# Tail of the last block: the final product, its low-rank deltas and the output stores split by PSUM bank

A Trainium2 kernel in raw Bass, reviewed for correctness before it was run.

## The reference

~~~python
import numpy as np
import jax
import jax.numpy as jnp
def _softmax(x, axis=-1):
    return jax.nn.softmax(x, axis=axis)
def _gelu(x):
    return jax.nn.gelu(x, approximate=True)
def _silu(x):
    return jax.nn.silu(x)
def _sigmoid(x):
    return jax.nn.sigmoid(x)
def _layernorm(x, axis=-1, eps=1e-05):
    m = jnp.mean(x, axis=axis, keepdims=True)
    v = jnp.var(x, axis=axis, keepdims=True)
    return (x - m) / jnp.sqrt(v + eps)
def _scatter_add(tgt, idx, src, axis=0):
    return tgt.at[idx].add(src)
def _segment_sum(src, seg, n):
    return jax.ops.segment_sum(src, seg, n)
kernel_name = 'mk_adaln_ffn_d1_seqx_r4_cbbf86'
def setup_inputs(seed: int=0):
    np.random.seed(seed)
    _w = jnp.asarray
    def _rec_inputs():
        import jax
        import jax.numpy as jnp
        _rk = jax.random.key(seed)
        x = -7.109e-05 + 0.9999 * jax.random.normal(jax.random.fold_in(_rk, 1), (64, 64, 1024), jnp.float32)
        _lenS = 64 - jax.random.randint(jax.random.fold_in(_rk, 7), (64,), 0, max(1, 64 // 4) + 1, jnp.int32)
        _lenS2 = 64 - jax.random.randint(jax.random.fold_in(_rk, 8), (64,), 0, max(1, 64 // 4) + 1, jnp.int32)
        itok_B_0_15 = jax.random.randint(jax.random.fold_in(_rk, 11), (64,), 0, 16, jnp.int32)
        return (x, itok_B_0_15)
    x, itok_B_0_15 = _rec_inputs()
    def _L0_cond_setup():
        import jax, jax.numpy as jnp
        import numpy as np
        B, C, T = (64, 64, 1024)
        S, D = (16, 64)
        key = jax.random.key(seed)
        k1, k2, k3 = jax.random.split(key, 3)
        x = jax.random.normal(k1, (B, C, T), dtype=jnp.float32)
        condition = jax.random.randint(k2, (B,), 0, S, dtype=jnp.int64)
        bound = float(np.sqrt(6.0 / C))
        weights = jax.random.uniform(k3, (S, C, D), dtype=jnp.float32, minval=-bound, maxval=bound)
        return {'x': x, 'condition': condition, 'weights': weights}
    _L0_cond_all = _L0_cond_setup()
    _L0_cond_in = {k: v for k, v in _L0_cond_all.items() if k in ('weights',)}
    del _L0_cond_all
    def _L0_ffn_setup():
        import jax, jax.numpy as jnp
        import numpy as np
        NUM_EXPERTS = 4
        HIDDEN = 1024
        RANK = 8
        ALPHA = 8.0
        SCALE = ALPHA / RANK
        key = jax.random.key(seed)
        ks = jax.random.split(key, 6)
        B, T, H, E, R = (4, 1024, HIDDEN, NUM_EXPERTS, RANK)
        x = jax.random.normal(ks[0], (B, T, H), dtype=jnp.float32)
        W_up = jax.random.normal(ks[1], (H, H), dtype=jnp.float32) / np.sqrt(H)
        gate_w = jax.random.normal(ks[2], (E, H), dtype=jnp.float32) / np.sqrt(H)
        expert_bias = jnp.zeros((E,), dtype=jnp.float32)
        lora_A = jax.random.normal(ks[3], (E, R, H), dtype=jnp.float32) / np.sqrt(H)
        lora_B = jax.random.normal(ks[4], (E, H, R), dtype=jnp.float32) * 0.01
        return {'x': x, 'W_up': W_up, 'gate_w': gate_w, 'expert_bias': expert_bias, 'lora_A': lora_A, 'lora_B': lora_B}
    _L0_ffn_all = _L0_ffn_setup()
    _L0_ffn_in = {k: v for k, v in _L0_ffn_all.items() if k in ('W_up', 'gate_w', 'expert_bias', 'lora_A', 'lora_B')}
    del _L0_ffn_all
    return {'x': x, 'itok_B_0_15': itok_B_0_15, 'L0_cond_weights': _L0_cond_in['weights'], 'L0_ffn_W_up': _L0_ffn_in['W_up'], 'L0_ffn_gate_w': _L0_ffn_in['gate_w'], 'L0_ffn_expert_bias': _L0_ffn_in['expert_bias'], 'L0_ffn_lora_A': _L0_ffn_in['lora_A'], 'L0_ffn_lora_B': _L0_ffn_in['lora_B']}
def reference(x, itok_B_0_15, L0_cond_weights, L0_ffn_W_up, L0_ffn_gate_w, L0_ffn_expert_bias, L0_ffn_lora_A, L0_ffn_lora_B):
    import jax
    import jax.numpy as jnp
    def _L0_cond_ref(x, condition, weights):
        import jax, jax.numpy as jnp
        import numpy as np
        B, C, T = (64, 64, 1024)
        S, D = (16, 64)
        W = weights[condition]
        return jnp.einsum('bct,bcd->bdt', x, W)
    def _L0_ffn_ref(x, W_up, gate_w, expert_bias, lora_A, lora_B):
        import jax, jax.numpy as jnp
        import numpy as np
        NUM_EXPERTS = 4
        HIDDEN = 1024
        RANK = 8
        ALPHA = 8.0
        SCALE = ALPHA / RANK
        B, T, H = x.shape
        E = gate_w.shape[0]
        x_flat = x.reshape(-1, H)
        logits = x_flat @ gate_w.T + expert_bias
        top1 = jnp.argmax(logits, axis=-1)
        one_hot = jax.nn.one_hot(top1, E, dtype=x_flat.dtype)
        base_out = jnp.einsum('bth,oh->bto', x, W_up)
        z = jnp.einsum('nh,erh->ner', x_flat, lora_A)
        d = jnp.einsum('ner,ehr->neh', z, lora_B) * SCALE
        delta = jnp.einsum('neh,ne->nh', d, one_hot)
        return base_out + delta.reshape(B, T, H)
    x = x + _L0_ffn_ref(_L0_cond_ref(x, itok_B_0_15, L0_cond_weights), L0_ffn_W_up, L0_ffn_gate_w, L0_ffn_expert_bias, L0_ffn_lora_A, L0_ffn_lora_B)
    return x
_drawn_inputs = setup_inputs
def setup_inputs(seed=0):
    import zlib
    import numpy as np
    out = dict(_drawn_inputs(seed))
    spreads = {'L0_ffn_expert_bias': (0.0, 0.1)}
    factors = {}
    for name, (base, spread) in spreads.items():
        noise = np.random.default_rng([zlib.crc32(name.encode()), seed]).standard_normal(out[name].shape)
        drawn = base * np.exp(spread * noise) if base else spread * noise
        out[name] = jnp.asarray(drawn.astype(out[name].dtype))
    for name, factor in factors.items():
        out[name] = (out[name] * factor).astype(out[name].dtype)
    return out
~~~

## The kernel before

This version passed the check below.

Parts that the change does not touch are left out, as marked.

~~~python
import concourse.bass as bass
from concourse import mybir
from contextlib import ExitStack
def adaln_ffn_kernel(
    nc: bass.Bass,
    x: bass.AP,
    cond_index: bass.AP,
    cond_weights: bass.AP,
    w_up: bass.AP,
    gate_w: bass.AP,
    expert_bias: bass.AP,
    lora_a: bass.AP,
    lora_b: bass.AP,
    out: bass.AP,
):
    fp32 = mybir.dt.float32
    fp32r = mybir.dt.float32r
    i32 = mybir.dt.int32
    ALU = mybir.AluOpType
    ACT = mybir.ActivationFunctionType
    AX = mybir.AxisListType
    B, C, T = x.shape
    S, _, D = cond_weights.shape
    O, _ = w_up.shape
    E, R, _ = lora_a.shape
    P = 128
    KC = T // P
    OC = O // P
    KH = KC // 2
    OH = OC // 2
    HALF = T // 2
    ER = E * R
    GC = E + ER
    BANK = 512
    QUARTER = BANK // 2
    BLOCKS = B // 4
    WARM_UP = 62
    ROUTE_STEPS = 7
    assert C == D and 2 * D == P and HALF == BANK and O == T and BLOCKS % 2 == 0
    x_pairs = x.rearrange("(n b) c t -> n (b c) t", b=2)
    cond_rows = cond_weights.rearrange("s c d -> c s d")
    out_pairs = out.rearrange("(n b) c t -> n (b c) t", b=2)
    OPS = ["a11", "a12", "a22", "s1", "s2", "s4", "s3"]
    ROUTED = ["a11", "a12", "s2", "s3"]
    WIDE = BANK + GC
    ctx = ExitStack()
    with ctx:
        def sb(name, shape, dt):
            return ctx.enter_context(nc.sbuf_tensor(name, shape, dt))
        def banks(name, n):
            return ctx.enter_context(nc.psum_tensor(name, [P, n, BANK], fp32))
        def sem(name):
            return ctx.enter_context(nc.semaphore(name))
        w_of, hl = {}, {}
        for op in ("a11", "a12", "s2", "s1", "s4"):
            w_of[op] = sb("w_" + op, [P, 2, KH, WIDE if op in ROUTED else BANK], fp32r)
        cond_hl = sb("cond_hl", [P, S, 2, D], fp32r)
        lora_b_hl = sb("lora_b_hl", [P, O], fp32r)
        ident = sb("ident", [P, P], fp32)
        plus = sb("plus", [P, P], fp32r)
# ... lines 61 to 63 left out
        index_sb = sb("index_sb", [1, B], i32)
        x_sb = sb("x_sb", [P, 4, T], fp32)
        x_hl = sb("x_hl", [P, 2, 2, T], fp32r)
        y_small = sb("y_small", [P, BANK], fp32)
        a11 = sb("a11", [P, BANK], fp32)
        a12 = sb("a12", [P, BANK], fp32)
        a21 = sb("a21", [P, BANK], fp32)
        a22 = sb("a22", [P, BANK], fp32)
        s1_sum = sb("s1_sum", [P, BANK], fp32)
        s2_sum = sb("s2_sum", [P, BANK], fp32)
        for op in ("a11", "a12", "s2", "s1"):
            hl[op] = sb("hl_" + op, [P, 2, KH, P], fp32r)
        partial = sb("partial", [P, GC], fp32)
        scores = sb("scores", [P, GC], fp32)
# ... lines 78 to 84 left out
        w_raw = raw.enter_context(nc.sbuf_tensor("w_raw", [P, OC, T], fp32))
        cond_sb = raw.enter_context(nc.sbuf_tensor("cond_sb", [P, S, D], fp32))
        router_sb = raw.enter_context(nc.sbuf_tensor("router_sb", [GC, T], fp32))
        lora_b_sb = raw.enter_context(nc.sbuf_tensor("lora_b_sb", [P, E, OC, R], fp32))
        raw.enter_context(nc.sbuf_tensor("raw_rest", [P, KH * 2 * GC - OC * ER], fp32))
        lora_b4 = raw.enter_context(nc.sbuf_tensor("lora_b4", [P, OC, 4, ER], fp32))
        raw.close()
        w_of["s3"] = sb("w_s3", [P, 2, KH, WIDE], fp32r)
        w_of["a22"] = sb("w_a22", [P, 2, KH, BANK], fp32r)
        for op in ("s4", "s3", "a22"):
            hl[op] = sb("hl_" + op, [P, 2, KH, P], fp32r)
        bank_x = banks("bank_x", 2)
        bank_y = banks("bank_y", 2)
        bank_b = banks("bank_b", 1)
        bank_c = banks("bank_c", 1)
        y_ps = banks("y_ps", 2)
        chains = [bank_x, bank_y]
        ident_zero = sem("ident_zero")
        ident_done = sem("ident_done")
# ... lines 104 to 113 left out
        x_loaded = [sem(f"x_loaded{s}") for s in range(4)]
        stored = [sem(f"stored{t}") for t in range(2)]
        cond_high = sem("cond_high")
        cond_low = sem("cond_low")
# ... lines 118 to 126 left out
        y_small_out = sem("y_small_out")
        y_summed = sem("y_summed")
        s1_added = sem("s1_added")
        s2_added = sem("s2_added")
        s3_added = sem("s3_added")
        s4_added = sem("s4_added")
        high = {op: sem("high_" + op) for op in OPS}
        low = {op: sem("low_" + op) for op in OPS}
        product_done = {op: sem("product_" + op) for op in OPS}
        p1_out = sem("p1_out")
        u2_out = sem("u2_out")
        u3_out = sem("u3_out")
        p5_out = sem("p5_out")
        route_step = sem("route_step")
        z_turned = sem("z_turned")
        z_ready = sem("z_ready")
        delta11 = sem("delta11")
        delta12 = sem("delta12")
        delta21 = sem("delta21")
        delta22 = sem("delta22")
        c11_out = sem("c11_out")
        c12_out = sem("c12_out")
        c21_out = sem("c21_out")
        c22_out = sem("c22_out")
        block = ctx.enter_context(nc.Block())
        def in_blocks(eng, period):
            with eng.Fori(0, BLOCKS // 2 - 1) as group:
                for n in range(2):
                    period(group * 2 + (n + 1), (n + 1) % 2, False)
            period(BLOCKS - 1, (BLOCKS - 1) % 2, True)
        def wide(ap):
            return ap.rearrange("q (a n) -> q a n", a=2)
        def x_part(par, t, half):
            return x_sb[:, 2 * par + t, half * BANK:(half + 1) * BANK]
        def halves_of(bank):
            return bank[:, :, :].rearrange("q n (g a d) -> q (n g) a d", a=2, d=D)
        FIRST_Y = [(y_ps, y_small), (bank_x, s1_sum), (bank_y, s2_sum), (y_ps, y_small)]
        S3_CUTS = list(range(0, KH * WIDE, BANK)) + [KH * WIDE]
        S3_PARTS = len(S3_CUTS) - 1
        bb, bc, y0, y1 = (bank_b, 0), (bank_c, 0), (y_ps, 0), (y_ps, 1)
        x0, x1, p0, p1 = (bank_x, 0), (bank_x, 1), (bank_y, 0), (bank_y, 1)
        TURNS = [("a11", 0, bc), ("a12", 0, bb), ("s4", 0, p0), ("a11", 1, bc), ("a12", 1, bb), ("s2", 0, y1),
                 ("s1", 0, bb), ("a11", 2, bc), ("s1", 1, bb), ("a11", 3, p1), ("s2", 1, p0), ("s4", 1, y1),
                 ("s4", 2, x1), ("a12", 2, bc), ("gate", 0, x0), ("s1", 2, bb), ("s4", 3, p0), ("lora", 0, y1),
                 ("a12", 3, p1), ("s2", 2, y0), ("s2", 3, bc), ("a22", 0, p0), ("a22", 1, y1), ("a22", 2, y0),
                 ("s1", 3, bc), ("a22", 3, p1), ("s3", 0, bb), ("s3", 1, y1), ("s3", 2, y0), ("s3", 3, y1),
                 ("s3", 4, bb), ("lora", 1, bc)]
        GROUPS = [(op, c) for op, c, _ in TURNS]
        BANK_OF = [bank for _, _, bank in TURNS]
        FREED_BY = []
        for g in range(len(GROUPS)):
            same = [f for f in range(g) if BANK_OF[f] == BANK_OF[g]]
            FREED_BY.append(same[-1] + 1 if same else 0)
        LAST_OF = {op: 1 + max(g for g, (o, _) in enumerate(GROUPS) if o == op) for op, _ in GROUPS}
        AT = {name: g for g, name in enumerate(GROUPS)}
        def turn_bank(g):
            bank, n = BANK_OF[g]
            return bank[:, n, :]
        def turn_target(op, c, part):
            at = c * P + (GC if op in ROUTED and c >= 2 else 0)
            return w_of[op][:, part, :, at:at + P]
        def gate_target(op, part):
            return w_of[op][:, part, :, QUARTER:QUARTER + GC]
        def flat_part(op, part, r):
            return w_of[op][:, part, :, :].rearrange("q k n -> q (k n)")[:, S3_CUTS[r]:S3_CUTS[r + 1]]
        def lora_columns(ap, h):
            return ap.rearrange("q (p j) -> q j p", j=OC)[:, h * OH:(h + 1) * OH, :]
        LOW_ROWS = slice(2 * ER, 4 * ER)
        @block.sync
        def _(sp):
            sp.dma_start(x_sb[:, 0, :], x_pairs[0]).then_inc(x_loaded[0], 16)
            sp.dma_start(cond_sb[C:2 * C, :, :], cond_rows).then_inc(cond_loaded, 16)
            sp.dma_start(index_sb[:, :], cond_index.rearrange("(a n) -> a n", a=1)).then_inc(index_loaded, 16)
            sp.dma_start(x_sb[:, 1, :], x_pairs[1]).then_inc(x_loaded[1], 16)
            for n in range(OC):
                c = n // 2 + OH * (n % 2)
                sp.dma_start(w_raw[:, c, :], w_up[c * P:(c + 1) * P, :]).then_inc(w_up_loaded[c], 16)
            for s in range(2, 4):
                sp.dma_start(x_sb[:, s, :], x_pairs[s]).then_inc(x_loaded[s], 16)
            def store(q, par, t, half):
                sp.dma_start(out_pairs[2 * q + t, :, half * BANK:(half + 1) * BANK], x_part(par, t, half))\
                    .then_inc(stored[t], 16)
            def load(q, par, t):
                sp.dma_start(x_sb[:, 2 * par + t, :], x_pairs[2 * q + 4 + t]).then_inc(x_loaded[2 * par + t], 16)
            def period(q, par, closing):
                sp.wait_ge(c11_out, q + 1)
                store(q, par, 0, 0)
                sp.wait_ge(c12_out, q + 1)
                store(q, par, 0, 1)
                if not closing:
                    sp.wait_ge(stored[0], 32 * q + 32)
                    load(q, par, 0)
                sp.wait_ge(c21_out, q + 1)
                store(q, par, 1, 0)
                sp.wait_ge(c22_out, q + 1)
                store(q, par, 1, 1)
                if not closing:
                    sp.wait_ge(stored[1], 32 * q + 32)
                    load(q, par, 1)
            period(0, 0, False)
            with sp.Fori(0, BLOCKS // 2 - 2) as group:
                for n in range(2):
                    period(group * 2 + (n + 1), (n + 1) % 2, False)
            period(BLOCKS - 3, (BLOCKS - 3) % 2, False)
            period(BLOCKS - 2, (BLOCKS - 2) % 2, True)
            period(BLOCKS - 1, (BLOCKS - 1) % 2, True)
            for t in range(2):
                sp.wait_ge(stored[t], 32 * BLOCKS)
        @block.gpsimd
        def _(pool):
            pool.memset(ident[:, :], 0.0).then_inc(ident_zero, 1)
            pool.memset(bias_sb[:, :], 0.0).then_inc(bias_zero, 1)
            pool.wait_ge(ident_zero, 1)
            pool.affine_select(out=ident[:, :], in_=ident[:, :], compare_op=ALU.not_equal, fill=1.0,
                               base=0, pattern=[[-1, P]], channel_multiplier=1).then_inc(ident_done, 1)
            for e in range(E):
                pool.memset(rank_w[:, e:e + 1], float(E - e)).then_inc(const_done, 1)
            pool.dma_start(router_sb[0:E, :], gate_w).then_inc(router_loaded, 16)
            pool.dma_start(router_sb[E:GC, :], lora_a.rearrange("e r t -> (e r) t")).then_inc(router_loaded, 16)
            pool.dma_start(lora_b_sb[:, :, :, :], lora_b.rearrange("e (p j) r -> p e j r", p=P))\
                .then_inc(lora_b_loaded, 16)
            pool.wait_ge(bias_zero, 1)
            pool.dma_start(bias_sb[:, 0:E], expert_bias.rearrange("(a n) -> a n", a=1).to_broadcast([P, E]))\
                .then_inc(bias_loaded, 16)
            pool.wait_ge(lora_b_loaded, 16)
            for n in range(4):
                pool.tensor_copy(lora_b4[:, :, n, :].rearrange("p j (e r) -> p j e r", e=E),
                                 lora_b_sb[:, :, :, :].rearrange("p e j r -> p j e r")).then_inc(lora_b_copied, 1)
            def add_s1(q):
                pool.wait_ge(y_summed, 4 * q + 4)
                pool.tensor_tensor(s1_sum[:, :], a21[:, :], a22[:, :], ALU.add).then_inc(s1_added, 1)
            def add_s2(q):
                pool.wait_ge(s1_added, q + 1)
# ... lines 260 to 262 left out
            def add_s4(q):
                pool.wait_ge(s2_added, q + 1)
                pool.wait_ge(low["a12"], q + 1)
                pool.tensor_tensor(a12[:, :], a12[:, :], s2_sum[:, :], ALU.subtract).then_inc(s4_added, 1)
            def add_t1_t2(c):
# ... lines 268 to 286 left out
            add_s4(0)
            def period(q, par, closing):
                pool.wait_ge(low["s1"], q)
                add_s1(q)
                pool.wait_ge(low["s2"], q)
                add_s2(q)
                add_s4(q)
# ... lines 294 to 296 left out
        def _(act):
            act.dma_start(cond_sb[0:C, :, :], cond_rows).then_inc(cond_loaded, 16)
            def split_x(q, par, t, used, halves=(0, 1)):
# ... lines 300 to 302 left out
                for b in halves:
                    rows = slice(b * C, (b + 1) * C)
                    act.activation(x_hl[rows, t, b, :], x_sb[rows, 2 * par + t, :], ACT.Copy).then_inc(x_high, 1)
            def move_small_y(q, t, h, bank=y_ps, to=y_small):
                act.wait_ge(y_done, 4 * q + 2 * t + h + 1)
                act.activation(to[:, :].rearrange("q (g d) -> q g d", d=D), halves_of(bank)[:, :, 1, :],
                               ACT.Copy).then_inc(y_small_out, 1)
            def round_operand(op, src, q, used):
                if used:
                    act.wait_ge(product_done[op], q)
                act.activation(hl[op][:, 0, :, :], src[:, :].rearrange("q (k n) -> q k n", n=P), ACT.Copy)\
                   .then_inc(high[op], 1)
            def round_a11(q, used):
# ... lines 316 to 320 left out
            def round_a22(q, used):
                act.wait_ge(y_summed, 4 * q + 4)
                round_operand("a22", a22, q, used)
            def round_s1(q, used):
                act.wait_ge(s1_added, q + 1)
# ... lines 326 to 335 left out
            def split_turned(op, c):
# ... lines 337 to 344 left out
                elif op == "lora":
                    src = bank.rearrange("q (j p) -> q j p", p=P)
                    act.activation(lora_columns(lora_b_hl[:, :], c), src, ACT.Copy).then_inc(turned_high, 1)
                elif op == "s3":
                    dst = flat_part("s3", 0, c)
# ... lines 350 to 353 left out
            def move_z(q, par, t, used):
                act.wait_ge(z_turned, 2 * q + t + 1)
                if used:
                    act.wait_ge(delta22 if t else delta12, q)
                src = chains[1 - par][:, 1, 0:P] if t else bank_c[:, 0, 0:P]
                act.activation(z_t[t][:, :], src, ACT.Copy).then_inc(z_ready, 1)
            split_x(0, 0, 0, False)
            act.wait_ge(cond_loaded, 32)
# ... lines 362 to 419 left out
            move_small_y(1, 1, 1)
            def period(q, par, closing):
                round_s1(q, True)
                round_s2(q, True)
# ... lines 424 to 427 left out
                round_a22(q, True)
                if not closing:
                    split_x(q + 1, 1 - par, 1, True)
                move_z(q, par, 0, True)
                if not closing:
                    move_small_y(q + 1, 0, 0)
                    round_a11(q + 1, True)
# ... lines 435 to 441 left out
        def _(pe):
            def load_index(q, t):
                return [pe.value_load(index_sb[0:1, bass.ds(4 * q + 2 * t + b, 1)], min_val=0, max_val=S - 1)
                        for b in range(2)]
            def make_y(q, t, h, index, bank=None):
                if h == 0:
                    pe.wait_ge(x_low, 4 * q + 2 * t + 2)
                if bank is None:
                    bank = y_ps
                    pe.wait_ge(y_summed, 4 * q + 2 * t + h)
                for k in range(h * KH, (h + 1) * KH):
                    for b in range(2):
                        at = (k % 2) * 2 * P + b * P
                        mm = pe.matmul(bank[:, k % KH // 2, at:at + P], x_hl[:, t, b, k * P:(k + 1) * P],
                                       cond_hl[:, index[b], :, :], start=True, stop=True)
                mm.then_inc(y_done, 1)
            def turn_weights(op, c):
                g = AT[op, c]
# ... lines 460 to 462 left out
                if op == "gate":
                    pe.wait_ge(router_loaded, 32)
                    for k in range(KC):
                        mm = pe.transpose(bank[:, k * GC:(k + 1) * GC], router_sb[:, k * P:(k + 1) * P],
                                          ident[0:GC, 0:GC])
                elif op == "lora":
                    pe.wait_ge(lora_b_copied, 4)
                    for j in range(OH):
                        mm = pe.transpose(bank[:, j * P:(j + 1) * P],
                                          lora_b4[:, c * OH + j, :, :].rearrange("p n q -> p (n q)"), ident[:, :])
                elif op == "s3":
                    pe.wait_ge(signs_done, 2)
                    pe.wait_ge(turned_low, LAST_OF["s2"])
                    for source, sign in (("s2", plus), ("a11", minus)):
                        for part in range(2):
                            src = flat_part(source, part, c)
                            mm = pe.matmul(bank[:, 0:src.shape[-1]], sign[:, :], src,
                                           start=(source == "s2" and part == 0), stop=(source == "a11" and part == 1))
                else:
                    if op == "a11":
                        pe.wait_ge(w_up_loaded[c], 16)
# ... lines 484 to 487 left out
                    elif op == "s1":
                        pe.wait_ge(t1_added, c + 1)
                        src = w_raw[:, c, 0:HALF]
                    elif op == "a22":
                        pe.wait_ge(t4_added, OH)
                        src = w_raw[:, c, HALF:T]
                    elif op == "s2":
                        pe.wait_ge(t2_added, c + 1)
                        src = w_raw[:, OH + c, 0:HALF]
                    else:
                        pe.wait_ge(w_up_loaded[OH + c], 16)
                        src = w_raw[:, OH + c, HALF:T]
                    for k in range(KH):
                        mm = pe.transpose(bank[:, k * P:(k + 1) * P], src[:, k * P:(k + 1) * P], ident[:, :])
                mm.then_inc(turned, 1)
            def multiply(op, q, bank, fresh):
                pe.wait_ge(low[op], q + 1)
                w = w_of[op]
                if op in ROUTED:
                    pieces = [(bank[:, 0, 0:QUARTER + GC], slice(0, QUARTER + GC)),
                              (bank[:, 1, 0:QUARTER], slice(QUARTER + GC, WIDE))]
                elif op == "a22":
                    pieces = [(bank[:, 0, 0:QUARTER], slice(0, QUARTER)),
                              (bank[:, 1, 0:QUARTER], slice(QUARTER, BANK))]
                else:
                    pieces = [(bank[:, 0, :], slice(0, BANK))]
                for k in range(KH):
                    for a, b in ((0, 0), (0, 1), (1, 0)):
                        for dst, cols in pieces:
                            mm = pe.matmul(dst, hl[op][:, a, k, :], w[:, b, k, cols],
                                           start=(fresh and k == 0 and a + b == 0),
                                           stop=(k == KH - 1 and a == 1), skip_group_check=not fresh)
                mm.then_inc(product_done[op], 1)
            def add_delta(t, dst, src):
                return pe.matmul(dst, z_t[t][:, :], src, start=False, stop=True, skip_group_check=True)
            def add_delta_pair(t, bank):
                for n in range(2):
                    mm = add_delta(t, bank[:, n, 0:QUARTER], lora_b_hl[:, n * QUARTER:(n + 1) * QUARTER])
                return mm
            def turn_z(dst, q, t):
                pe.wait_ge(route_step, ROUTE_STEPS * (2 * q + t + 1))
                pe.transpose(dst, z_parts[:, :, :].rearrange("p n q -> p (n q)"), ident[:, :]).then_inc(z_turned, 1)
            def delta11_of(q, pair):
                pe.wait_ge(z_ready, 2 * q + 1)
                add_delta_pair(0, pair).then_inc(delta11, 1)
            def delta12_of(q):
                add_delta(0, bank_c[:, 0, :], lora_b_hl[:, BANK:O]).then_inc(delta12, 1)
            def last_product(q, chain):
                pe.wait_ge(u3_out, q + 1)
                multiply("a22", q, chain, False)
            def second_delta(q, chain):
                pe.wait_ge(z_ready, 2 * q + 2)
                add_delta_pair(1, chain).then_inc(delta21, 1)
                pe.wait_ge(p5_out, q + 1)
                add_delta(1, bank_b[:, 0, :], lora_b_hl[:, BANK:O]).then_inc(delta22, 1)
            def turn_second_z(q, pair):
                pe.wait_ge(c11_out, q + 1)
                turn_z(pair[:, 1, 0:P], q, 1)
            pe.wait_ge(ident_done, 1)
            for _ in range(WARM_UP):
                pe.transpose(bank_x[:, 0, 0:P], ident[:, :], ident[:, :])
            pe.wait_ge(index_loaded, 16)
            index = [load_index(0, t) for t in range(2)]
            pe.wait_ge(cond_low, 1)
            make_y(0, 0, 0, index[0], FIRST_Y[0][0])
            turn_weights("a11", 0)
            turn_weights("a12", 0)
            turn_weights("s4", 0)
            make_y(0, 0, 1, index[0], FIRST_Y[1][0])
            turn_weights("a11", 1)
            turn_weights("a12", 1)
            pe.wait_ge(turned_low, AT["s4", 0] + 1)
            make_y(0, 1, 0, index[1], FIRST_Y[2][0])
            pe.wait_ge(y_summed, 1)
            turn_weights("s2", 0)
# ... lines 563 to 584 left out
            for c in range(OH - 1):
                turn_weights("a22", c)
            turn_weights("s1", 3)
            turn_weights("a22", 3)
            for r in range(3):
                turn_weights("s3", r)
            pe.wait_ge(turned_low, AT["a22", 3] + 1)
            multiply("a12", 0, bank_y, True)
            index[1] = load_index(1, 1)
            for r in range(3, S3_PARTS):
                turn_weights("s3", r)
            pe.wait_ge(p1_out, 1)
            multiply("s2", 0, bank_x, False)
            pe.wait_ge(turned_low, AT["s3", 3] + 1)
            make_y(1, 0, 0, index[0])
            turn_weights("lora", 1)
            pe.wait_ge(turned_low, AT["s3", 4] + 1)
            multiply("s1", 0, bank_b, True)
            pe.wait_ge(u2_out, 1)
            multiply("s3", 0, bank_x, False)
            make_y(1, 0, 1, index[0])
            pe.wait_ge(turned_low, AT["lora", 1] + 1)
            turn_z(bank_c[:, 0, 0:P], 0, 0)
            last_product(0, bank_x)
            delta11_of(0, bank_y)
            make_y(1, 1, 0, index[1])
# ... lines 611 to 613 left out
            make_y(1, 1, 1, index[1])
            second_delta(0, bank_x)
            def period(q, par, closing):
                chain, pair = chains[par], chains[1 - par]
                pe.wait_ge(c11_out, q)
                multiply("a11", q, chain, True)
                index = [None, None]
                if not closing:
                    index[0] = load_index(q + 1, 0)
                pe.wait_ge(c21_out, q)
                multiply("a12", q, pair, True)
                pe.wait_ge(p1_out, q + 1)
                multiply("s2", q, chain, False)
                if not closing:
                    make_y(q + 1, 0, 0, index[0])
                pe.wait_ge(c12_out, q)
                turn_z(bank_c[:, 0, 0:P], q, 0)
                pe.wait_ge(c22_out, q)
                multiply("s1", q, bank_b, True)
                delta11_of(q, pair)
                if not closing:
                    make_y(q + 1, 0, 1, index[0])
                pe.wait_ge(u2_out, q + 1)
                multiply("s3", q, chain, False)
                if not closing:
                    index[1] = load_index(q + 1, 1)
                    make_y(q + 1, 1, 0, index[1])
                multiply("s4", q, bank_c, True)
                delta12_of(q)
                if not closing:
                    make_y(q + 1, 1, 1, index[1])
                turn_second_z(q, pair)
                last_product(q, chain)
                second_delta(q, chain)
            in_blocks(pe, period)
        @block.vector
        def _(dve):
            def split_x(q, par, t, b):
                rows, other = slice(b * C, (b + 1) * C), slice((1 - b) * C, (2 - b) * C)
                dve.wait_ge(x_high, 4 * q + 2 * t + b + 1)
                dve.tensor_tensor(x_hl[other, t, b, :], x_sb[rows, 2 * par + t, :],
                                  x_hl[rows, t, b, :].bitcast(fp32), ALU.subtract).then_inc(x_low, 1)
            def sum_y(dst, q, t, h, bank=y_ps, small=y_small):
                dve.wait_ge(y_small_out, 4 * q + 2 * t + h + 1)
                dve.tensor_tensor(dst[:, :].rearrange("q (g d) -> q g d", d=D), halves_of(bank)[:, :, 0, :],
                                  small[:, :].rearrange("q (g d) -> q g d", d=D), ALU.add).then_inc(y_summed, 1)
            def low_operand(op, src, q):
                dve.wait_ge(high[op], q + 1)
                dve.tensor_tensor(hl[op][:, 1, :, :], src[:, :].rearrange("q (k n) -> q k n", n=P),
                                  hl[op][:, 0, :, :].bitcast(fp32), ALU.subtract).then_inc(low[op], 1)
            def split_turned(op, c):
                g = AT[op, c]
                bank = turn_bank(g)
                dve.wait_ge(turned_high, g + 1)
                if op == "gate":
                    halves = bank[:, 0:KC * GC].rearrange("q (h k c) -> q h k c", h=2, c=GC)
                    for to, half in (("a11", 0), ("a12", 1)):
                        dve.tensor_tensor(gate_target(to, 1), halves[:, half], gate_target(to, 0).bitcast(fp32),
# ... lines 672 to 674 left out
                elif op == "lora":
                    src = bank.rearrange("q (j p) -> q j p", p=P)
                    dst = lora_columns(lora_b_hl[LOW_ROWS, :], c)
                    dve.tensor_tensor(dst, src[LOW_ROWS], dst.bitcast(fp32), ALU.subtract).then_inc(turned_low, 1)
                elif op == "s3":
                    dst = flat_part("s3", 1, c)
                    dve.tensor_tensor(dst, bank[:, 0:dst.shape[-1]], flat_part("s3", 0, c).bitcast(fp32),
                                      ALU.subtract).then_inc(turned_low, 1)
                else:
                    dve.tensor_tensor(turn_target(op, c, 1), bank.rearrange("q (k n) -> q k n", n=P),
                                      turn_target(op, c, 0).bitcast(fp32), ALU.subtract).then_inc(turned_low, 1)
            def score(bank, addend):
                dve.tensor_tensor(scores[:, :], bank[:, 0, QUARTER:QUARTER + GC], addend[:, :], ALU.add)\
                   .then_inc(route_step, 1)
            def route(q, t, used=True):
# ... lines 690 to 708 left out
            def add_pair(bank, par, t, half):
                return dve.tensor_tensor(wide(x_part(par, t, half)), bank[:, :, 0:QUARTER], wide(x_part(par, t, half)),
                                         ALU.add)
            def add_bank(bank, par, t, half):
                return dve.tensor_tensor(x_part(par, t, half), bank[:, 0, :], x_part(par, t, half), ALU.add)
            def after_p1(q, par):
                dve.wait_ge(product_done["a11"], q + 1)
                dve.tensor_tensor(partial[:, :], chains[par][:, 0, QUARTER:QUARTER + GC], bias_sb[:, :], ALU.add)
                add_pair(chains[par], par, 0, 0).then_inc(p1_out, 1)
            def after_p2(q, par, used=True):
                dve.wait_ge(product_done["a12"], q + 1)
                dve.wait_ge(p1_out, q + 1)
                score(chains[1 - par], partial)
                route(q, 0, used)
            def after_p6(q, par):
                dve.wait_ge(product_done["s2"], q + 1)
                add_pair(chains[par], par, 0, 1).then_inc(u2_out, 1)
            def after_p5(q, par):
                dve.wait_ge(product_done["s1"], q + 1)
                dve.wait_ge(u2_out, q + 1)
                add_bank(bank_b, par, 0, 1).then_inc(p5_out, 1)
            def after_delta11(q, par):
                dve.wait_ge(delta11, q + 1)
                add_pair(chains[1 - par], par, 0, 0).then_inc(c11_out, 1)
            def after_p7(q, par):
                dve.wait_ge(product_done["s3"], q + 1)
                score(chains[par], bias_sb)
                add_pair(chains[par], par, 1, 1).then_inc(u3_out, 1)
            def after_delta12(q, par):
                dve.wait_ge(delta12, q + 1)
                dve.wait_ge(p5_out, q + 1)
                add_bank(bank_c, par, 0, 1).then_inc(c12_out, 1)
            def after_delta21(q, par):
                dve.wait_ge(delta21, q + 1)
                add_pair(chains[par], par, 1, 0).then_inc(c21_out, 1)
            def after_delta22(q, par):
                dve.wait_ge(delta22, q + 1)
                dve.wait_ge(u3_out, q + 1)
                add_bank(bank_b, par, 1, 1).then_inc(c22_out, 1)
            for b in range(2):
                split_x(0, 0, 0, b)
# ... lines 750 to 764 left out
            split_turned("a11", 2)
            sum_y(a22, 0, 1, 1, *FIRST_Y[3])
            low_operand("a11", a11, 0)
            split_turned("s1", 1)
# ... lines 769 to 780 left out
            low_operand("a12", a12, 0)
            split_turned("a22", 0)
            split_turned("a22", 1)
            split_turned("a22", 2)
            split_turned("s1", 3)
            split_turned("a22", 3)
            dve.wait_ge(bias_loaded, 16)
            dve.wait_ge(const_done, E)
# ... lines 789 to 799 left out
            low_operand("s3", a21, 0)
            after_p2(0, 0, False)
            sum_y(a11, 1, 0, 0)
            split_turned("lora", 1)
            low_operand("a22", a22, 0)
            after_p7(0, 0)
            split_x(1, 1, 1, 1)
            low_operand("s4", a12, 0)
            dve.wait_ge(low["s4"], 1)
            sum_y(a12, 1, 0, 1)
            route(0, 1)
# ... lines 811 to 815 left out
            low_operand("a12", a12, 1)
            sum_y(a22, 1, 1, 1)
            def period(q, par, closing):
                after_delta21(q - 1, 1 - par)
                low_operand("s1", s1_sum, q)
                low_operand("s2", s2_sum, q)
                after_delta22(q - 1, 1 - par)
                after_p1(q, par)
                if not closing:
                    for b in range(2):
                        split_x(q + 1, 1 - par, 0, b)
                after_p2(q, par)
                low_operand("s4", a12, q)
                low_operand("s3", a21, q)
                after_p6(q, par)
                low_operand("a22", a22, q)
                if not closing:
                    split_x(q + 1, 1 - par, 1, 0)
                    sum_y(a11, q + 1, 0, 0)
                    split_x(q + 1, 1 - par, 1, 1)
                    low_operand("a11", a11, q + 1)
                after_p5(q, par)
                after_delta11(q, par)
                if not closing:
                    sum_y(a12, q + 1, 0, 1)
                    low_operand("a12", a12, q + 1)
                after_p7(q, par)
                route(q, 1)
                if not closing:
                    sum_y(a21, q + 1, 1, 0)
                after_delta12(q, par)
                if not closing:
                    sum_y(a22, q + 1, 1, 1)
            in_blocks(dve, period)
            after_delta21(BLOCKS - 1, (BLOCKS - 1) % 2)
            after_delta22(BLOCKS - 1, (BLOCKS - 1) % 2)
_INS = ['x', 'itok_B_0_15', 'L0_cond_weights', 'L0_ffn_W_up', 'L0_ffn_gate_w', 'L0_ffn_expert_bias',
        'L0_ffn_lora_A', 'L0_ffn_lora_B']
def kernel(**inputs):
    import numpy as _np
    import concourse.bacc as _bacc
    from concourse import mybir as _mybir
    from concourse.bass_utils import run_bass_kernel_spmd as _run
    nc = _bacc.Bacc("TRN2", target_bir_lowering=False, num_devices=1)
    arrays, args = {}, []
    for name in _INS:
        a = _np.ascontiguousarray(inputs[name])
        arrays[f"in_{name}_dram"] = a
        args.append(nc.dram_tensor(f"in_{name}_dram", a.shape, _mybir.dt.from_np(a.dtype), kind="ExternalInput").ap())
    args.append(nc.dram_tensor("out_dram", inputs['x'].shape, _mybir.dt.float32, kind="ExternalOutput").ap())
    adaln_ffn_kernel(nc, *args)
    r = _run(nc, [arrays], core_ids=[0])
    return r.results[0]["out_dram"]
~~~

## The change

The change shortens the end of the kernel, where nothing is left to overlap with the last product, the second delta, the final adds and the store. In the last block the PE finishes the first bank of the chain (product `a22`, then its delta), adds the `bank_b` delta, and only then runs the delta and product for the second bank. VectorE and the store queue thus work on the first quarter and on the other half while the PE is still multiplying. One new semaphore, `last_out`, announces the last quarter, and the final wait on `stored[1]` grows by one DMA.

~~~diff
--- before.py
+++ after.py
@@ -147,14 +147,17 @@
         c11_out = sem("c11_out")
         c12_out = sem("c12_out")
         c21_out = sem("c21_out")
         c22_out = sem("c22_out")
+        last_out = sem("last_out")
         block = ctx.enter_context(nc.Block())
         def in_blocks(eng, period):
             with eng.Fori(0, BLOCKS // 2 - 1) as group:
                 for n in range(2):
                     period(group * 2 + (n + 1), (n + 1) % 2, False)
             period(BLOCKS - 1, (BLOCKS - 1) % 2, True)
+        def is_last(q):
+            return isinstance(q, int) and q == BLOCKS - 1
         def wide(ap):
             return ap.rearrange("q (a n) -> q a n", a=2)
         def x_part(par, t, half):
             return x_sb[:, 2 * par + t, half * BANK:(half + 1) * BANK]
@@ -205,8 +208,11 @@
                 sp.dma_start(x_sb[:, s, :], x_pairs[s]).then_inc(x_loaded[s], 16)
             def store(q, par, t, half):
                 sp.dma_start(out_pairs[2 * q + t, :, half * BANK:(half + 1) * BANK], x_part(par, t, half))\
                     .then_inc(stored[t], 16)
+            def store_quarter(q, par, n):
+                cols = slice(n * QUARTER, (n + 1) * QUARTER)
+                sp.dma_start(out_pairs[2 * q + 1, :, cols], x_sb[:, 2 * par + 1, cols]).then_inc(stored[1], 16)
             def load(q, par, t):
                 sp.dma_start(x_sb[:, 2 * par + t, :], x_pairs[2 * q + 4 + t]).then_inc(x_loaded[2 * par + t], 16)
             def period(q, par, closing):
                 sp.wait_ge(c11_out, q + 1)
@@ -215,12 +221,20 @@
                 store(q, par, 0, 1)
                 if not closing:
                     sp.wait_ge(stored[0], 32 * q + 32)
                     load(q, par, 0)
-                sp.wait_ge(c21_out, q + 1)
-                store(q, par, 1, 0)
-                sp.wait_ge(c22_out, q + 1)
-                store(q, par, 1, 1)
+                if is_last(q):
+                    sp.wait_ge(c21_out, q + 1)
+                    store_quarter(q, par, 0)
+                    sp.wait_ge(c22_out, q + 1)
+                    store(q, par, 1, 1)
+                    sp.wait_ge(last_out, 1)
+                    store_quarter(q, par, 1)
+                else:
+                    sp.wait_ge(c21_out, q + 1)
+                    store(q, par, 1, 0)
+                    sp.wait_ge(c22_out, q + 1)
+                    store(q, par, 1, 1)
                 if not closing:
                     sp.wait_ge(stored[1], 32 * q + 32)
                     load(q, par, 1)
             period(0, 0, False)
@@ -230,9 +244,9 @@
             period(BLOCKS - 3, (BLOCKS - 3) % 2, False)
             period(BLOCKS - 2, (BLOCKS - 2) % 2, True)
             period(BLOCKS - 1, (BLOCKS - 1) % 2, True)
             for t in range(2):
-                sp.wait_ge(stored[t], 32 * BLOCKS)
+                sp.wait_ge(stored[t], 32 * BLOCKS + 16 * t)
         @block.gpsimd
         def _(pool):
             pool.memset(ident[:, :], 0.0).then_inc(ident_zero, 1)
             pool.memset(bias_sb[:, :], 0.0).then_inc(bias_zero, 1)
@@ -534,8 +548,25 @@
                 add_delta(0, bank_c[:, 0, :], lora_b_hl[:, BANK:O]).then_inc(delta12, 1)
             def last_product(q, chain):
                 pe.wait_ge(u3_out, q + 1)
                 multiply("a22", q, chain, False)
+            def finish(q, chain):
+                pe.wait_ge(u3_out, q + 1)
+                pe.wait_ge(low["a22"], q + 1)
+                for n in range(2):
+                    cols = slice(n * QUARTER, (n + 1) * QUARTER)
+                    if n == 1:
+                        add_delta(1, chain[:, 1, 0:QUARTER], lora_b_hl[:, cols])
+                    for k in range(KH):
+                        for a, b in ((0, 0), (0, 1), (1, 0)):
+                            mm = pe.matmul(chain[:, n, 0:QUARTER], hl["a22"][:, a, k, :], w_of["a22"][:, b, k, cols],
+                                           start=False, stop=(k == KH - 1 and a == 1), skip_group_check=True)
+                    if n == 0:
+                        pe.wait_ge(z_ready, 2 * q + 2)
+                        add_delta(1, chain[:, 0, 0:QUARTER], lora_b_hl[:, cols]).then_inc(delta21, 1)
+                        pe.wait_ge(p5_out, q + 1)
+                        add_delta(1, bank_b[:, 0, :], lora_b_hl[:, BANK:O]).then_inc(delta22, 1)
+                mm.then_inc(product_done["a22"], 1)
             def second_delta(q, chain):
                 pe.wait_ge(z_ready, 2 * q + 2)
                 add_delta_pair(1, chain).then_inc(delta21, 1)
                 pe.wait_ge(p5_out, q + 1)
@@ -642,10 +673,13 @@
                 delta12_of(q)
                 if not closing:
                     make_y(q + 1, 1, 1, index[1])
                 turn_second_z(q, pair)
-                last_product(q, chain)
-                second_delta(q, chain)
+                if closing:
+                    finish(q, chain)
+                else:
+                    last_product(q, chain)
+                    second_delta(q, chain)
             in_blocks(pe, period)
         @block.vector
         def _(dve):
             def split_x(q, par, t, b):
@@ -846,10 +880,17 @@
                 after_delta12(q, par)
                 if not closing:
                     sum_y(a22, q + 1, 1, 1)
             in_blocks(dve, period)
-            after_delta21(BLOCKS - 1, (BLOCKS - 1) % 2)
-            after_delta22(BLOCKS - 1, (BLOCKS - 1) % 2)
+            last, par = BLOCKS - 1, (BLOCKS - 1) % 2
+            def add_quarter(n):
+                cols = x_sb[:, 2 * par + 1, n * QUARTER:(n + 1) * QUARTER]
+                return dve.tensor_tensor(cols, chains[par][:, n, 0:QUARTER], cols, ALU.add)
+            dve.wait_ge(delta21, BLOCKS)
+            add_quarter(0).then_inc(c21_out, 1)
+            after_delta22(last, par)
+            dve.wait_ge(product_done["a22"], BLOCKS)
+            add_quarter(1).then_inc(last_out, 1)
 _INS = ['x', 'itok_B_0_15', 'L0_cond_weights', 'L0_ffn_W_up', 'L0_ffn_gate_w', 'L0_ffn_expert_bias',
         'L0_ffn_lora_A', 'L0_ffn_lora_B']
 def kernel(**inputs):
     import numpy as _np
~~~

## The check

The check is the build for the chip, then a run in the instruction-level simulator with its race detector on. The run must end, and the outputs must be finite and agree with the reference within bounds. The ways it can end:

A. it passes
B. a data race: two accesses to the same memory (SBUF, PSUM or DRAM) that nothing orders, a PSUM bank conflict among them
C. a semaphore race: a wait that different increments can meet, or an increment or clear that is not ordered with a wait and can change what the wait sees
D. deadlock or hang: instructions wait on each other for ever, whether the build finds the cycle, the simulator stops, or the run times out
E. NaN or inf turns up in an output or on the way
F. wrong values: finite, but they differ from the reference by more than the check allows
G. a read of memory that was never written or still holds another tile's data, or an access out of bounds
H. the build refuses the kernel: no space, an operand or instruction that the hardware rules do not allow, or a check of the builder such as low-precision accumulation
I. the chip stops the program with an error

## The review, before the run

**PSUM: the chain (least trust).** With B = 64, BLOCKS = 16. The closing block is q = 15, par = 1, so the chain is `bank_y` and the pair is `bank_x`.
- Each `bank_y[:, n, :]` is 512 fp32, exactly one 2 KiB bank.
- After `delta21`, VectorE reads `chains[par][:, 0, 0:QUARTER]` while the PE writes `bank_b`, then `chain[:, 1, 0:QUARTER]`.
- After `delta22`, VectorE reads `bank_b` while the PE still writes chain bank 1.
- VectorE reads chain bank 1 only after `dve.wait_ge(product_done["a22"], BLOCKS)`, which the very last matmul raises.
- At no point do two engines share a bank. ACT's last PSUM read, `move_z` with t=1, is of `bank_x`.
- Earlier VectorE reads of the chain in `after_p7` are closed by `pe.wait_ge(u3_out, q + 1)`.

**Completion marks.** `delta21` now sits on the bank-0 delta, the last bank-0 write. The twelve product matmuls come before it in PE order, and the old code relied on the same order. `product_done["a22"]` moves to the last bank-1 matmul and so covers that bank's delta too.

**Accumulation.** The fresh `a11` product has started columns 0:256 of both banks. Every matmul in `finish` uses `start=False`, so putting the delta before the product in bank 1 only reorders a sum. Each bank's last matmul has `stop=True`, and `skip_group_check=True` is kept. The `cols` slices match the old `a22` pieces and `add_delta_pair`: 0:256 into bank 0, 256:512 into bank 1.

**Operands.**
- `hl["a22"]` is guarded by `pe.wait_ge(low["a22"], q + 1)`.
- `z_t[1]` is guarded by `z_ready >= 32`, waited in the n = 0 branch before both later reads.
- The bank-1 delta reads `z_t[1]` after `delta22` fires, which is one of the waits of the next `move_z`. There is no next block.

**Counts.**
- `delta21`, `delta22` and `product_done["a22"]`: one from block 0, fourteen from the loop (`Fori` 0..7, two each), one from `finish`, so 16 against waits of BLOCKS = 16.
- ACT's `round_operand` at q = 15 wants `product_done["a22"]` at 15, which block 14 gives.
- `c21_out` and `c22_out` reach 16; `last_out` reaches 1.
- `stored[0]`: 32 × 16 = 512. `stored[1]`: 32 × 15 + 48 = 528. The final wait `32 * BLOCKS + 16 * t` asks 512 and 528, the full totals, so no partial mix of DMAs can meet it.
- The last reuse wait, block 13's 448, comes before the extra DMA is issued.

**Which block takes the new path.** SP passes `closing=True` for both q = 14 and q = 15. `is_last` needs a Python int equal to 15, so block 14 keeps the two half stores. PE's `closing` holds only for 15. Loop expressions fail `isinstance`, as they should.

**x_sb and output.**
- Quarters 0:256 and 256:512 of `x_sb[:, 3, :]` match `wide(x_part(1, 1, 0))` over banks 0 and 1.
- `after_delta22` writes 512:1024 and keeps its `u3_out` wait for the earlier add there.
- Each DMA follows its own semaphore. The three output ranges are disjoint and cover 0:1024 of pair 31 of 32.
- `add_quarter(1)` writes bytes that no store in flight reads.

**Deadlock.**
- VectorE raises `c12_out`, `c21_out`, `c22_out`, `last_out` in that order, and SP waits in the same order.
- `finish` waits on `u3_out`, `low["a22"]`, `z_ready` and `p5_out`. Each is raised by work that does not depend on `finish`.

**Build.** Operand shapes and dtypes are those used before, with a 256-column moving operand. One more semaphore still fits the 256 on the core, of which some are reserved. The new local `par` in the vector block shadows nothing: the helpers shown take `par` as a parameter, and no such outer name existed before.

**Numerics.** The terms are the same; only the addition order in one bank changes.

Chances: A 94, B 2, C 1, D 1, E 0.3, F 0.7, G 0.3, H 0.5, I 0.2.

Forecast: A.

## The result

The version passed the check. It also gave the right result on a Trainium2 chip.

## Which parts matter

Each of these was run through the same check:

- the change without its part at lines 209 to 222 (from `def load(q, par, t):`) of the kernel before: failed with a data race ("RaceCondition: Single-core race (core 0) / WRITE(x_sb) without proper synchronization with prior op READ(x_sb) that updates stored1 to 496, but this WRITE only waited on stored1 >= 448. The prior op is SDMA packets on HWDGE queue of SP (qSPDynamicHW) engines 0,1,2,3,4,5,6,7,8,9,10,11,12,13,14,15 (#104 on engine 0). / Prior Instruction I-214 :  SP DMACopy wait:S[c21_out]>=16 out=[dt.float32@out_dram_set+4063232:[[1024, 128], [1, 512]]] in=[dt.float32@x_sb_set+3072:[[4096, 128], [1, 512]]] queue=qSPDynamicHW mode=Copy oob_is_err=True cce_op=AluOpType.bypas")
- the change without its part at lines 646 to 851 (from `last_product(q, chain)`) of the kernel before: deadlocked ("DeadlockException: Deadlock detected! / simulate(): machine quiescent with 5 timeline(s) still parked — deadlock: /   core 0 I-218: parked on SemWait { wait: SyncWait { sync_type: semaphore, id: 178, ant_name: Some("last_out"), wait_mode: sem_ge_imm, wait_value: Some(1), wait_reg: None }, receive_overhead_ns: 0 }")

## Why

**The three stores read `x_sb` only after its bytes are final.** In block 15 the slot is `2 * par + 1` = 3, and the half 0:512 of that slot is now finished in two steps.
- `add_quarter(0)` writes columns 0:256 and raises `c21_out`; `store_quarter(q, par, 0)` reads only those columns.
- `add_quarter(1)` writes 256:512 and raises `last_out`; `sp.wait_ge(last_out, 1)` stands in front of `store_quarter(q, par, 1)`.

The first run with a part left out decides this place. Without the new SP branch, the old `store(q, par, 1, 0)` goes out on `c21_out` and reads 512 columns while VectorE still has 256:512 to write. The tool reports a WRITE of `x_sb` against that READ.

Its numbers agree with the code. The read brings `stored1` to 496, which is 32 × 15 + 16. The write is ordered only behind 448, which is block 13's `32 * q + 32`. The offset 3072 is slot 3 of 1024 columns, and 4063232 is pair 31 × 131072.

**`last_out` has one producer.** In code order, VectorE's tail runs `add_quarter(0)`, `after_delta22`, the wait on `product_done["a22"]`, then `add_quarter(1).then_inc(last_out, 1)`. SP waits on `c21_out`, `c22_out`, then `last_out`.

The second run leaves out both the call of `finish` and the VectorE tail. The old `after_delta21` and `after_delta22` then stand there, and neither raises `last_out`. SP is left parked on `last_out` at 1. This is a wait with no increment behind it, not a cycle.

**The store count.** `stored[1]` gets 32 × 15 + 48 = 528, and `32 * BLOCKS + 16 * t` asks for 528. With the old bound of 512, one DMA's worth of increments could still be outstanding when SP finishes. That slip is not run.

**PSUM banks.** In `finish`, `delta21` sits on the last write to `chain[:, 0, 0:QUARTER]`, `delta22` on the last write to `bank_b`, and `product_done["a22"]` on the last write to `chain[:, 1, 0:QUARTER]`. VectorE's tail waits for each before reading that bank, so the overlap is always between different banks. An increment moved one matmul group early would set a VectorE read against a PE write in one bank. That is not run.

**Accumulation.** The fresh `a11` product opens both banks of `bank_y`, and every matmul in `finish` has `start=False`. Running the delta before the product in bank 1 is therefore only a different order of addition. A `start=True` on that delta would have discarded the sums of `a11`, `s2` and `s3`; not run.

**`z_t[1]`.** The wait on `z_ready` for 32 comes in the `n == 0` branch, ahead of all three deltas in PE order. The bank-1 delta still reads `z_t[1]` after `delta22` has fired. In an earlier block that would still be ordered, because ACT's next `move_z` waits not only on `delta22` but first on `z_turned`, which PE raises to the awaited count with a transpose issued after that delta. `finish` is called only under `closing`, which on PE is block 15 alone.

**What the evidence does not settle.** The two runs show that the SP part and the compute part need each other. They do not separate the call of `finish` from the VectorE tail, nor test the final wait alone. No time is shown, so whether the tail became shorter is open.

## On a chip

This version gave the right result on a Trainium2 chip, so little is left open for it, though the number of chip runs is not shown. The Trainium skill ("PSUM — Partial Sum Buffer") says two engines on one bank and quadrant at once raise an error and can spoil data, and that near the edge of the overlap data can be wrong even without the error. By the code, the safety here rests on semaphores, not on timing: those set at the last write of each bank, and `u3_out` and `p5_out` for VectorE's earlier reads.

## The review in hindsight

The forecast was right. The step that decided it was tracing the output bytes: "Each DMA follows its own semaphore", together with "`add_quarter(1)` writes bytes that no store in flight reads". The first run with a part left out fails at exactly that point.

The counts also held. The review's 448 for the last reuse wait is the number in the tool's message, and its 15 blocks of 32 on `stored[1]` fit the 496 there.

The review put its least trust in the PSUM chain. Neither run with a part left out touches the bank order there by itself, so that argument rests on the code and on the passing runs. The review noticed that `z_t[1]` is read after `delta22` and closed the point correctly with "There is no next block." No real flaw is found.

## What to carry to other kernels

When a finished region is split so that part of it can leave early, check that every store and every add is split at the same columns, and that each store waits for the add of its own part. An old whole-region store behind the first part's semaphore races with the second part's write. A new semaphore also needs its increment wherever its wait is reached: here the wait in the SP branch, without the call of `finish` and the new VectorE tail, hung. Recount the final wait for the extra DMA, because the Trainium skill ("DMA: Bandwidth & Descriptors") says only the full increments show that all data has landed.
